# A change to a kernel

A Trainium2 kernel in Tile for eight cores. Each change is traced through the code before it is run; then its result is given, and at the end why.

## The inputs

From the reference program:

~~~python
kernel_name = 'mk_adaln_d1_jaxref_r8_c0fe92'
~~~

The reference program's inputs, by name, type and shape, before any split over the cores:

~~~text
L0_attn_hidden_states: bfloat16 [1, 2048, 512]
L0_attn_W_in: bfloat16 [2048, 512]
L0_attn_conv_w: bfloat16 [1024, 4]
L0_attn_conv_b: bfloat16 [1024]
L0_attn_Wx: bfloat16 [64, 1024]
L0_attn_dt_ln_w: bfloat16 [32]
L0_attn_b_ln_w: bfloat16 [16]
L0_attn_c_ln_w: bfloat16 [16]
L0_attn_Wdt: bfloat16 [1024, 32]
L0_attn_dt_bias: bfloat16 [1024]
L0_attn_A: bfloat16 [1024, 16]
L0_attn_D_param: bfloat16 [1024]
L0_attn_W_out: bfloat16 [512, 1024]
L0_ffn_W: bfloat16 [512, 512]
L0_ffn_b: bfloat16 [512]
L0_ffn_A: bfloat16 [512, 32]
L0_ffn_Bmat: bfloat16 [32, 512]
L0_ffn_LiMEs: bfloat16 [8, 32]
L0_c: bfloat16 [1, 512]
L0_wmod: bfloat16 [512, 3072]
~~~

## The kernel

This version passes the check below. Parts that the changes do not touch are left out, as marked.

~~~python
from concourse import mybir
import concourse.bass as bass
from concourse.libnrt import CoreAddress
from concourse.replica_groups import get_dma_mask_from_physical, logical_to_physical_core_id
AF = mybir.ActivationFunctionType
OP = mybir.AluOpType
AX = mybir.AxisListType
ET = mybir.EngineType
BF = mybir.dt.bfloat16
F32 = mybir.dt.float32
# ... lines 11 to 17 stand in the diff
        "L0_attn_conv_w": (SHARD, None),
        "L0_attn_conv_b": (SHARD,),
        "L0_attn_Wx": (None, SHARD),
        "L0_attn_Wdt": (SHARD, None),
# ... lines 22 to 24 left out
        "L0_attn_W_out": (SHARD, None),
        "L0_ffn_W": (SHARD, None),
        "L0_ffn_b": (SHARD,),
        "L0_ffn_Bmat": (None, SHARD),
    }
def kernel(tc, ins, outs):
    nc = tc.nc
    G = [list(range(8))]
    x = ins["L0_attn_hidden_states"]
    out = outs[0]
    pid = nc.partition_id()
    from contextlib import ExitStack
    with ExitStack() as es:
        cp = es.enter_context(tc.sbuf_pool(name="const", bufs=1))
        wk = es.enter_context(tc.sbuf_pool(name="work", bufs=2))
        big = es.enter_context(tc.sbuf_pool(name="big", bufs=1))
        rg = es.enter_context(tc.sbuf_pool(name="ring", bufs=3))
        ps = es.enter_context(tc.psum_pool(name="ps", bufs=3))
        psw = es.enter_context(tc.psum_pool(name="psw", bufs=2))
        psx = es.enter_context(tc.psum_pool(name="psx", bufs=1))
        psy = es.enter_context(tc.psum_pool(name="psy", bufs=1))
        es.enter_context(tc.manual_schedule(engines={ET.PE, ET.Activation, ET.DVE, ET.Pool, ET.SP}))
        def row(ap1d):
            return ap1d.unsqueeze(0)
        def col(ap1d):
            return ap1d.unsqueeze(1)
        cpx = es.enter_context(tc.sbuf_pool(name="xch", bufs=1))
        moda = cpx.tile([128, 8, 2], F32, name="moda")
        hfall = big.tile([128, N * 514], BF, name="hfall", tag="hs")
        hf = []
        hf2 = big.tile([128, 4096], BF, name="hf2")
        for c, (base, T) in enumerate(CHUNKS):
            v = hf2[:] if c == 2 else hfall[:, base * 4:(base + T) * 4]
            hf.append(v.rearrange("p (r k a t) -> p r k a t", r=8, k=4, a=2))
        rps = [cpx.tile([64, 8, T // 8], BF, name=f"rp{c}") for c, (b_, T) in enumerate(CHUNKS)]
        bcd = [nc.dram_tensor(f"bcd{c}", [64, 2, 8, T // 16], BF) for c, (b_, T) in enumerate(CHUNKS)]
        dts = [cpx.tile([32, 2, 8, T // 16], BF, name=f"dt{c}") for c, (b_, T) in enumerate(CHUNKS)]
        plA = cpx.tile([128, 8, 512], BF, name="plA")
        plB = cpx.tile([128, 8, 424], BF, name="plB")
        yrs = [cpx.tile([128, 8, 128], BF, name=f"yr{g}") for g in range(2)]
# ... lines 65 to 68 left out
        dsts += [[plA[:]], [yrs[0][:]], [yrs[1][:]], [mr[:]], [plB[:]]]
        XMOD, XH, XA, XN, XW, XY, XM = 0, (1, 2, 3), (4, 6, 8), (5, 7, 9), (10, 14), (11, 12), 13
        cm = tc.collective(replica_groups=G, shared_outs=[d for l in dsts for d in l], sems=len(dsts))
        cc = cm.__enter__()
        def xsend(i, *sends):
            inc = 0
            for dst, src, kw in sends:
# ... lines 76 to 82 stand in the diff
            nc.sync.dma_start(out=xt[g][off:off + To, :], in_=x[0, bass.ds(pid * To + base, To), :])
        cT = cp.tile([128, 4], BF, name="cT")
        nc.scalar.dma_start(out=cT[:], in_=ins["L0_c"][0, :].rearrange("(k p) -> p k", p=128))
        wm = ins["L0_wmod"].rearrange("(k p) m -> p k m", p=128)
        wmc = cp.tile([128, 2, 4, 128], BF, name="wmc")
        for j in range(2):
            nc.scalar.dma_start(out=wmc[:, j, :, :], in_=wm[:, :, bass.ds(pid * 128 + 1536 * j, 128)])
        W_in = ins["L0_attn_W_in"]
        wnat = cp.tile([128, 2, H], BF, name="wnat")
        for j in range(2):
            nc.sync.dma_start(out=wnat[:, j, :], in_=W_in[bass.ds(pid * DC + D * j, DC), :])
# ... lines 94 to 99 left out
        small = cp.tile([128, 4 + 1 + 1 + N], BF, name="small")
        nc.sync.dma_start(out=small[:, 0:4], in_=ins["L0_attn_conv_w"][:, :])
        nc.sync.dma_start(out=small[:, 4:5], in_=col(ins["L0_attn_conv_b"][:]))
        wx = cp.tile([64, DC], BF, name="wx")
        nc.sync.dma_start(out=wx[:], in_=ins["L0_attn_Wx"][:, :])
        nc.sync.dma_start(out=small[:, 5:6], in_=col(ins["L0_attn_D_param"][:]))
        nc.sync.dma_start(out=small[:, 6:6 + N], in_=ins["L0_attn_A"][:, :])
        wdt = cp.tile([128, R], BF, name="wdt")
        nc.sync.dma_start(out=wdt[:], in_=ins["L0_attn_Wdt"][:, :])
        dtb = cp.tile([1, DC], BF, name="dtb")
        nc.sync.dma_start(out=dtb[:], in_=row(ins["L0_attn_dt_bias"][:]))
        lnw = cp.tile([64, 1], BF, name="lnw")
# ... lines 112 to 118 stand in the diff
        nc.gpsimd.memset(blk[0:32, 0:32], 1.0 / 32)
        nc.gpsimd.memset(blk[0:32, 32:64], 0.0)
        nc.gpsimd.memset(blk[32:64, 0:32], 0.0)
        nc.gpsimd.affine_select(out=blk[32:64, 32:48], in_=blk[32:64, 32:48], compare_op=OP.is_ge, fill=0.0,
# ... lines 123 to 125 left out
        def ln_stats(src):
            st = wk.tile([128, 6], F32, name="bnst")
            nc.vector.bn_stats(st[:], src[:])
# ... lines 129 to 131 left out
            nc.vector.tensor_scalar(rs[:], mv[:, 1:2], 1e-5, None, OP.add)
            nc.gpsimd.tensor_tensor(rs[:], rs[:], mhalf[:, 0:1], OP.pow)
            return mv, rs
        def ln_apply(src, mv, rs, nb=1):
            xn = wk.tile([128, H], BF, name="xn")
            w = H // nb
            for b in range(nb):
                nc.vector.tensor_scalar(xn[:, b * w:(b + 1) * w], src[:, b * w:(b + 1) * w], mv[:, 0:1], rs[:],
                                        OP.subtract, OP.mult)
            return xn
        def transpose4(xn):
            p = ps.tile([128, 4, 128], BF, tag="m", name="ptr")
            for k in range(4):
                nc.tensor.transpose(p[:, k, :], xn[:, k * 128:(k + 1) * 128], ident[:])
            return p
# ... lines 147 to 152 stand in the diff
        nc.vector.memset(eps6[:], 1e-6)
        eps5 = cp.tile([128, 1], F32, name="eps5")
# ... lines 155 to 161 stand in the diff
            off = own[c][1]
            ho = wk.tile([128, 4, 2, To // 2], BF, name=f"ho{c}", bufs=1)
            nc.vector.tensor_copy(ho[:], p[:, :, off:off + To].rearrange("p k (t a) -> p k a t", a=2))
            return ho
        def hf_view(c, k):
            return hf[c][:, :, k, :, :].rearrange("p r a t -> p a r t")
        def h_send(c, ho):
            xsend(XH[c], (hf[c], ho[:], dict(repeat="R p k a t -> S p R k a t")))
        def warm(n):
            pwm = psw.tile([128, 512], F32, name="w")
            for i in range(n):
                nc.tensor.matmul(pwm[:], ident[:], ones[:], start=True, stop=True)
        warm(7)
# ... lines 175 to 178 left out
        pmod = ps.tile([128, 2], F32, tag="m", name="pmod")
# ... lines 180 to 184 left out
        xsend(XMOD, (moda[:], mown[:], dict(repeat="R p e -> S p R e")))
        warm(2)
        xn0 = ln_apply(xt[0], *st0)
        p0 = transpose4(xn0)
        ho0 = hf_out(0, p0)
        h_send(0, ho0)
# ... lines 191 to 205 stand in the diff
        for k in range(4):
            nc.vector.tensor_scalar(wT[:, 0, k, :], wTr[:, 0, k, :], ca1[:, k:k + 1], None, OP.mult)
        sab = cp.tile([128, 2, 4], BF, name="sab")
        nc.vector.tensor_copy(sab[:, 0, :], moda[:, 0:4, 0])
        nc.vector.tensor_tensor(sab[:, 1, :], moda[:, 0:4, 0], sab[:, 0, :], OP.subtract)
        bu = cp.tile([128, 2], F32, name="bu")
        def w_bias(j):
            pbu = ps.tile([128, 1], F32, tag="m", name="pbu")
            for i in range(8):
                nc.tensor.matmul(pbu[:], wTr[:, j, i % 4, :], sab[:, i // 4, i % 4:i % 4 + 1],
                                 start=(i == 0), stop=(i == 7))
            nc.vector.tensor_copy(bu[:, j:j + 1], pbu[:])
        p1 = transpose4(xn1)
        pwx = ps.tile([128, 64], BF, tag="m", name="ptr")
# ... lines 220 to 227 stand in the diff
        dconv = cp.tile([128, 4, 128], BF, name="dconv")
        for k in range(4):
            nc.gpsimd.tensor_scalar(dconv[:, k, :], identf[:], smf[:, k:k + 1], None, OP.mult)
        h_send(2, ho2)
        Af = smf[:, 6:6 + N]
# ... lines 233 to 302 stand in the diff
                          dict(rearrange="R p a S t -> S p R a t")))
        praws, sqs, pmss, rss, nrms = {}, {}, {}, {}, {}
        def ssm_sum(c):
            To = CHUNKS[c][1] // 8
            praws[c] = ps.tile([64, To], F32, tag="m", name="praw")
            for r in range(8):
                nc.tensor.matmul(praws[c][:], ident[0:64, 0:64], rps[c][:, r, :], start=(r == 0), stop=(r == 7))
        def ssm_raw(c):
            To = CHUNKS[c][1] // 8
            raw = wk.tile([64, To], F32, name=f"raw{c}", bufs=1)
            nc.vector.tensor_copy(raw[:], praws[c][:])
            praws[c] = raw
        def ssm_sq(c):
            sqs[c] = wk.tile([64, CHUNKS[c][1] // 8], BF, name=f"sq{c}", bufs=1)
            nc.scalar.activation(sqs[c][:], praws[c][:], AF.Square)
        def ssm_ms(c):
            To = CHUNKS[c][1] // 8
            pmss[c] = ps.tile([64, To], F32, tag="m", name="pms")
            nc.tensor.matmul(pmss[c][:], blk[:], sqs[c][:], start=True, stop=True)
        def ssm_rs(c):
            rss[c] = wk.tile([64, CHUNKS[c][1] // 8], F32, name=f"rs{c}", bufs=1)
            nc.scalar.activation(rss[c][:], pmss[c][:], AF.Ln, bias=eps6[:])
            nc.scalar.activation(rss[c][:], rss[c][:], AF.Exp, scale=-0.5)
        def ssm_nrm(c):
            nrms[c] = wk.tile([64, CHUNKS[c][1] // 8], BF, name=f"nrm{c}", bufs=1)
            nc.vector.scalar_tensor_tensor(out=nrms[c][:], in0=praws[c][:], scalar=lnwf[:], in1=rss[c][:],
                                           op0=OP.mult, op1=OP.mult)
        def ag_send(c):
            nv = nrms[c][:].rearrange("p (a t) -> p a t", a=2)
            kw = dict(repeat="R p a t -> S p a R t")
            xsend(XN[c], (bcd[c][:, :, :, :], nv, kw), (dts[c][:], nv[0:32], kw))
        deltas, dus, dss = {}, {}, {}
        def alloc_delta(c):
            T = CHUNKS[c][1]
            deltas[c] = big.tile([128, T], F32, name="delta", bufs=2)
            dus[c] = big.tile([128, T], BF, name="du", bufs=2)
# ... lines 339 to 363 stand in the diff
            nc.gpsimd.tensor_tensor(dss[c][:], deltas[c][:, 0:T // 2], deltas[c][:, T // 2:T], OP.add)
        steps = []
        for c, (base, T) in enumerate(CHUNKS):
            w = 1024 // T
# ... lines 368 to 374 stand in the diff
            c, n, w = steps[s]
            T = CHUNKS[c][1]
            t = rg.tile([128, w, T], BF, name=nm, bufs=bufs)
            nc.sync.dma_start(out=t[:], in_=bass.AP(bcd[c], (r0 + n) * T, [[0, 128], [T, w], [1, T]]))
            return t
        def A_b(s):
            bt_[s] = load_row(s, 32, "Bt", 4)
        def A_c(s):
            ct_[s] = load_row(s, 48, "Ct", 6)
        def A_bc(c):
            T = CHUNKS[c][1]
            bt = wk.tile([16, T // 2], BF, name="bt16", bufs=1)
            ct = wk.tile([16, T // 2], BF, name="ct16", bufs=1)
            nc.sync.dma_start(out=bt[:], in_=bass.AP(bcd[c], 32 * T, [[T, 16], [1, T // 2]]))
            nc.sync.dma_start(out=ct[:], in_=bass.AP(bcd[c], 48 * T, [[T, 16], [1, T // 2]]))
            btct[c] = (bt, ct)
        def B_exp(s):
            c, n, w = steps[s]
            T = CHUNKS[c][1]
            aeos[s] = rg.tile([128, w, T], BF, name="aeo", bufs=5)
            Ps[s] = rg.tile([128, w, T // 2], F32, name="P", bufs=4)
            for i in range(w):
                nc.scalar.activation(aeos[s][:, i, :], deltas[c][:], AF.Exp, scale=Af[:, n + i:n + i + 1])
            for i in range(w):
                nc.scalar.activation(Ps[s][:, i, :], dss[c][:], AF.Exp, scale=Af[:, n + i:n + i + 1])
        def C_b(s):
            c, n, w = steps[s]
            T = CHUNKS[c][1]
            bs[s] = rg.tile([128, w, T], BF, name="b", bufs=3)
            nc.vector.tensor_tensor(bs[s][:], dus[c][:].unsqueeze(1).to_broadcast([128, w, T]), bt_[s][:],
                                    OP.mult)
        def C_w(s):
            c, n, w = steps[s]
            T = CHUNKS[c][1]
            Tp = T // 2
            w2 = rg.tile([128, w, Tp], BF, name="w2", bufs=2)
            nc.vector.tensor_tensor(w2[:], aeos[s][:, :, Tp:T], bs[s][:, :, 0:Tp], OP.mult)
            ws[s] = psw.tile([128, w, Tp], F32, name="w")
            nc.tensor.matmul(ws[s][:], ident[:], bs[s][:, :, Tp:T], start=True, stop=False)
            nc.tensor.matmul(ws[s][:], ident[:], w2[:], start=False, stop=True)
        Sc = {}
        def D_scan(s):
            c, n, w = steps[s]
            Tp = CHUNKS[c][1] // 2
# ... lines 419 to 426 left out
            S = Sc[c]
# ... lines 428 to 430 left out
        def E_q(s):
            c, n, w = steps[s]
            Tp = CHUNKS[c][1] // 2
            qs[s] = rg.tile([128, w, Tp], BF, name="q", bufs=4)
            nc.vector.tensor_tensor(qs[s][:], aeos[s][:, :, 0:Tp], Sc[c][:, n:n + w, 0:Tp], OP.mult)
        def F_sc(s, eng):
            c, n, w = steps[s]
            T = CHUNKS[c][1]
            Tp = T // 2
            scs[s] = rg.tile([128, w, Tp], BF, name="sc", bufs=4)
            eng.tensor_tensor(scs[s][:], Sc[c][:, n:n + w, 1:Tp + 1], ct_[s][:, :, Tp:T], OP.mult)
        def F_qc(s, eng):
            c, n, w = steps[s]
            Tp = CHUNKS[c][1] // 2
            qcs[s] = rg.tile([128, w, Tp], BF, name="qc", bufs=4)
            eng.tensor_tensor(qcs[s][:], qs[s][:], ct_[s][:, :, 0:Tp], OP.mult)
        ys = {}
        dcbs = {}
        def cb_pre(c):
            Tp = CHUNKS[c][1] // 2
# ... lines 451 to 456 left out
        def cb_post(c):
            Tp = CHUNKS[c][1] // 2
            dcb = wk.tile([128, Tp], BF, name="dcb", bufs=1)
            nc.vector.tensor_tensor(dcb[:], dcbs[c][:], dus[c][:, 0:Tp], OP.mult)
            dcbs[c] = dcb
        def y_init(c):
            Tp = CHUNKS[c][1] // 2
            ys[c] = [psy.tile([128, Tp], F32, name=f"y{a}") for a in range(2)]
            for a in range(2):
                nc.tensor.matmul(ys[c][a][:], dD[:], us[c][:, a, :], start=True, stop=False)
            nc.tensor.matmul(ys[c][0][:], ident[:], dcbs[c][:], start=False, stop=False)
        def G_y(s):
            c, n, w = steps[s]
            for a, t in ((1, scs[s]), (0, qcs[s])):
                for i in range(w):
                    nc.tensor.matmul(ys[c][a][:], ident[:], t[:, i, :], start=False, stop=(n + i == N - 1))
        y2 = [big.tile([128, 1024], BF, name=f"y2_{g}", tag=f"y2_{g}") for g in range(2)]
        def y_out(c):
            base, T = CHUNKS[c]
            Tp = T // 2
            g, o = (0, base) if c < 2 else (1, 0)
            for a in ((0, 1) if c < 2 else (1, 0)):
                nc.vector.tensor_tensor(y2[g][:, o:o + T].rearrange("p (t a) -> p a t", a=2)[:, a, :], ys[c][a][:],
                                        gs_[c][:, a * Tp:(a + 1) * Tp], OP.mult)
        tw = {}
        pl = cp.tile([128, 936], BF, name="pl")
        nc.gpsimd.memset(pl[:, 800:936], 0.0)
        wk_bm = cp.tile([R, 64], F32, name="bmh")
# ... lines 485 to 491 stand in the diff
            tw["srep"] = srep
        def w_gate2():
            p = psw.tile([128, 2, 64], F32, tag="w", name="pg")
            for k in range(8):
                nc.tensor.matmul(p[:], tw["srep"][:, k, :], wmr[:, k % 4, :, :], start=(k == 0), stop=(k == 7))
            tw["pg"] = p
        def w_gate3():
            p = tw["pg"]
            pgs = wk.tile([128, 2, 64], F32, name="pgs", bufs=1)
            nc.vector.tensor_copy(pgs[:], p[:])
            sg = wk.tile([128, 2, 64], F32, name="gsg", bufs=1)
            nc.vector.tensor_scalar(sg[:], pgs[:], 0.0, 2.0, OP.is_ge, OP.mult)
            mag = wk.tile([128, 2, 64], F32, name="gmag", bufs=1)
            nc.vector.scalar_tensor_tensor(out=mag[:], in0=pgs[:], scalar=-1.0, in1=pgs[:], op0=OP.mult, op1=OP.max)
            nc.vector.tensor_scalar(mag[:], mag[:], 0.25, None, OP.max)
            go = wk.tile([128, 2, 64], F32, name="go", bufs=1)
            nc.vector.scalar_tensor_tensor(out=go[:], in0=sg[:], scalar=-1.0, in1=mag[:], op0=OP.add, op1=OP.mult)
            tw["go"] = go
# ... lines 510 to 516 stand in the diff
        def w_evict1():
            nc.vector.tensor_tensor(pl[:, 0:512].rearrange("p (k o) -> p k o", k=8), tw["p1"][:],
                                    tw["go"][:, 0:1, :].to_broadcast([128, 8, 64]), OP.mult)
        def w_trans2():
            p = psw.tile([128, 5, 64], BF, tag="w", name="ptr")
            for k in range(4):
                nc.tensor.transpose(p[:, k, :], wf_n[:, k * 128:(k + 1) * 128], ident[0:64, 0:64])
            nc.tensor.transpose(p[0:R, 4, 0:8], li[:], ident[0:8, 0:8])
            tw["p2"] = p
        def w_evict2():
            go, p = tw["go"], tw["p2"]
            nc.vector.tensor_tensor(pl[:, 512:768].rearrange("p (k o) -> p k o", k=4), p[:, 0:4, :],
                                    go[:, 1:2, :].to_broadcast([128, 4, 64]), OP.mult)
# ... lines 530 to 535 stand in the diff
            nc.gpsimd.tensor_copy(pl[0:1, 928:936], bro[:, 0:8])
        def w_send(i):
            if i == 0:
                xsend(XW[0], (plA[:], pl[:, 0:512], dict(repeat="R p f -> S p R f")))
            else:
                xsend(XW[1], (plB[:], pl[:, 512:936], dict(repeat="R p f -> S p R f")))
# ... lines 542 to 545 left out
        bms = plB[0:R, :, 352:416]
        brow8 = plB[0:1, 0, 416:424]
        x1s = [cp.tile([128, H], F32, name=f"x1_{g}") for g in range(2)]
        zts = [cp.tile([R, 128], BF, name=f"zt_{g}") for g in range(2)]
        mx = cp.tile([128, 2], F32, name="mx")
# ... lines 551 to 560 stand in the diff
                nc.tensor.matmul(tt[g]["X"][:], ident[:], xt[g][:], start=True, stop=False)
            for r in range(lo, hi):
                nc.tensor.matmul(tt[g]["X"][:], yrs[g][:, r, :], woT[:, r, :, :], start=False, stop=(r == 7))
        def t_ln1(g):
            X = tt[g]["X"]
            st = wk.tile([128, 6], F32, name="bnst")
            nc.vector.bn_stats(st[:], X[:])
            mv = wk.tile([128, 2], F32, name="bnmv")
            nc.vector.bn_aggr(mv[:], st[:])
# ... lines 570 to 576 stand in the diff
            pt = []
            for h in range(2):
                p = ps.tile([128, 2, 128], BF, tag="m", name="ptr")
# ... lines 580 to 582 left out
            tt[g]["pt"] = pt
        def t_mod(g):
            pt = tt[g]["pt"]
            hT = [wk.tile([128, 128], BF, name=f"hT{g}_{k}", bufs=1) for k in range(4)]
            for k in range(4):
                if g == 0 or k < 2:
                    nc.scalar.activation(hT[k][:], pt[k], AF.Identity, scale=tw["cb"][:, k:k + 1],
                                         bias=moda[:, k, 1:2])
                else:
# ... lines 592 to 597 stand in the diff
            for k in range(4):
                nc.tensor.matmul(pz[:], fa[:, k, :], hT[k][:], start=(k == 0), stop=(k == 3))
            pa = ps.tile([64, 16], F32, tag="m", name="pa")
# ... lines 601 to 603 left out
            nc.tensor.matmul(pa[:, 0:8], ones[0:1, 0:64], brow8, start=False, stop=True)
            tt[g]["pa"] = pa
            nc.scalar.copy(zts[g][:], pz[:])
        def t_anchor(g):
            pa = tt[g]["pa"]
            nc.tensor.matmul(pa[:, 8:16], zts[g][:].rearrange("p (t a) -> p a t", a=2)[:, 1, :], tw["liT"][:],
                             start=True, stop=True)
            nc.vector.tensor_reduce(mx[64 * g:64 * g + 64, :], pa[:].rearrange("p (s e) -> p s e", s=2), axis=AX.X,
                                    op=OP.max, apply_absolute_value=True)
            nc.vector.tensor_copy(hsl[64 * g:64 * g + 64, :], pa[:])
        def t_h(g, lo=0, hi=5):
            hT = tt[g]["hT"]
            if lo == 0:
                tt[g]["F"] = (psx if g == 0 else psw).tile([128, 512], F32, name=("x" if g == 0 else "w"))
            for k in range(lo, min(hi, 4)):
                nc.tensor.matmul(tt[g]["F"][:], hT[k][:], wfT[:, k, :, :], start=(k == 0), stop=False)
# ... lines 620 to 686 stand in the diff
        def at(s, f, *a):
            bg[s].append(lambda: f(*a))
# ... lines 689 to 736 stand in the diff
            at(s0 + 1, cb_post, c)
# ... lines 738 to 781 stand in the diff
        t_send(1)
        warm(4)
        t_oproj(1, 0, 8)
        t_ln1(1)
        t_ln2(1)
        t_mod(1)
        t_z(1)
        t_anchor(1)
        xsend(XM, (mr[:], mx[:], dict(repeat="R p e -> S p R e")))
        cm.__exit__(None, None, None)
        of = big.tile([128, 2, 8, H], BF, name="of", tag="hs")
# ... lines 793 to 796 left out
        t_h(1, 0, 2)
        gm = wk.tile([128, 2], F32, name="gm")
        nc.vector.tensor_reduce(gm[:], mr[:].rearrange("p r e -> p e r"), axis=AX.X, op=OP.max)
        pm = ps.tile([2, 128], F32, tag="m", name="pm")
        nc.tensor.transpose(pm[:], gm[:], identf[:])
        t_h(1, 2, 4)
        m1 = wk.tile([2, 1], F32, name="m1")
        nc.vector.tensor_reduce(m1[:], pm[:], axis=AX.X, op=OP.max)
        md = wk.tile([2, 2], F32, name="md")
        nc.vector.tensor_scalar(md[:], identf[0:2, 0:2], m1[:], None, OP.mult)
        pb = ps.tile([128, 2], F32, tag="m", name="pb")
        nc.tensor.matmul(pb[:], onesf[:], md[:], start=True, stop=True)
        t_h(1, 4, 5)
# ... lines 810 to 854 left out
        def store(g, ranks, src):
            for c, (base, T) in enumerate(CHUNKS):
# ... lines 857 to 860 left out
                dst = out[0, base:base + T, :].rearrange("(r t) h -> t r h", r=8)
                eng = nc.sync if off == 0 else nc.scalar
                eng.dma_start(out=dst[:, ranks[0]:ranks[1], :], in_=src[off:off + To])
        for arm in tc.SwitchCoreId([ET.Pool, ET.SP, ET.Activation]):
            rank = arm.logical % 8
            phys = [logical_to_physical_core_id(arm.logical - rank + r, arm.node_id_4) for r in range(8)]
            if rank:
                to = CoreAddress.from_physical(phys[0])
                for g in range(2):
                    cc2.remote_dma(of[:, g, rank, :], ob[g][:], remote_sem=cc2.sems[2 * g + rank // 4], pid=to.pnc,
# ... lines 871 to 880 left out
~~~

## The check

Each version is built for the chip and then run in the instruction-level simulator with its race detector on. The run must end, and the outputs must be finite and agree with the reference within bounds. A version can fail by a data race, a semaphore race, a deadlock, NaN or inf, wrong values, a read of memory that it has not written, or a refusal by the build. The simulator fills memory that was never written with NaN and refuses most reads of bytes that still belong to an earlier tile. Tile gives a tile its slot at its first write; tiles of one tag take their slots in the order in which the code first writes them, while other ready work may be reordered; a deadlock over slots is found when the kernel is built.

## Change 1, to the kernel above

~~~diff
--- before.py
+++ after.py
@@ -11,7 +11,8 @@
 H, D, N, R, L = 512, 1024, 16, 32, 2048
 NCORE = 8
 DC = D // NCORE
-CHUNKS = [(0, 512), (512, 512), (1024, 1024)]
+CHUNKS = [(0, 256), (256, 768), (1024, 1024)]
+BLK = [256, 384, 512]
 SHARD = ("core_a", "core_b", "hbm")
 def input_shard_spec():
     return {
@@ -76,7 +77,7 @@
                 inc += cc.remote_dma_broadcast_einops(dst, src, remote_sem=cc.sems[i], **kw)
             cc.wait_inc(cc.sems[i], inc, acquire=dsts[i])
         xt = [cp.tile([128, H], BF, name=f"xt{g}") for g in range(2)]
-        own = [(0, 0), (0, 64), (1, 0)]
+        own = [(0, 0), (0, 32), (1, 0)]
         for c, (base, T) in enumerate(CHUNKS):
             To = T // NCORE
             g, off = own[c]
@@ -112,7 +113,7 @@
         nc.gpsimd.dma_start(out=lnw[0:32, :], in_=col(ins["L0_attn_dt_ln_w"][:]))
         nc.gpsimd.dma_start(out=lnw[32:48, :], in_=col(ins["L0_attn_b_ln_w"][:]))
         nc.gpsimd.dma_start(out=lnw[48:64, :], in_=col(ins["L0_attn_c_ln_w"][:]))
-        mhalf = cp.tile([128, 128], F32, name="mhalf")
+        mhalf = cp.tile([128, 1], F32, name="mhalf")
         nc.gpsimd.memset(mhalf[:], -0.5)
         blk = cp.tile([64, 64], BF, name="blk")
         nc.gpsimd.memset(blk[:], 1.0 / 16)
@@ -147,6 +148,22 @@
         nc.scalar.preload_act_table_set("silu_and_others")
         ce = cp.tile([128, 4], F32, name="ce")
         nc.scalar.activation(ce[:], cT[:], AF.Silu)
+        wo_n = cp.tile([64, D], BF, name="wo_n")
+        wf_n = cp.tile([64, H], BF, name="wf_n")
+        wmr = cp.tile([128, 4, 2, 64], BF, name="wmr")
+        fa = cp.tile([128, 4, R], BF, name="fa")
+        bro = cp.tile([1, 64], BF, name="bro")
+        bmo = cp.tile([R, 64], BF, name="bmo")
+        li = cp.tile([8, R], BF, name="li")
+        nc.scalar.dma_start(out=wmr[:, :, 0, :], in_=wm[:, :, bass.ds(pid * 64 + 2 * H, 64)])
+        nc.scalar.dma_start(out=wmr[:, :, 1, :], in_=wm[:, :, bass.ds(pid * 64 + 5 * H, 64)])
+        nc.scalar.dma_start(out=wo_n[:], in_=ins["L0_attn_W_out"][:, :])
+        nc.scalar.dma_start(out=wf_n[:], in_=ins["L0_ffn_W"][:, :])
+        nc.scalar.dma_start(out=li[:], in_=ins["L0_ffn_LiMEs"][:, :])
+        def tail_loads():
+            nc.sync.dma_start(out=fa[:], in_=ins["L0_ffn_A"].rearrange("(k p) d -> p k d", p=128))
+            nc.sync.dma_start(out=bro[:], in_=row(ins["L0_ffn_b"][:]))
+            nc.sync.dma_start(out=bmo[:], in_=ins["L0_ffn_Bmat"][:, :])
         ones = cp.tile([128, 512], BF, name="ones")
         nc.vector.memset(ones[:], 1.0)
         eps6 = cp.tile([64, 1], F32, name="eps6")
@@ -155,7 +172,7 @@
         nc.vector.memset(eps5[:], 1e-5)
         upre = big.tile([128, 2, 2 + L // 2], BF, name="upre")
         nc.vector.memset(upre[:, :, 0:2], 0.0)
-        S_tiles = [hfall[:, 4096:4096 + N * 258].rearrange("p (n t) -> p n t", n=N), big.tile([128, N, 258], BF, name="S1", tag="Sb")]
+        S_tiles = [hfall[:, 4096:4096 + N * 130].rearrange("p (n t) -> p n t", n=N), big.tile([128, N, 386], BF, name="S1", tag="Sb")]
         nc.vector.memset(S_tiles[0][:, :, 0:1], 0.0)
         def hf_out(c, p):
             To = CHUNKS[c][1] // NCORE
@@ -191,15 +208,17 @@
         ho1 = hf_out(1, p0)
         h_send(1, ho1)
         wTr = cp.tile([128, 2, 4, 128], BF, name="wTr")
-        def w_in(j):
+        def w_in(j, copy):
             p = ps.tile([128, 4, 128], BF, tag="m", name="ptr")
             for k in range(4):
                 nc.tensor.transpose(p[:, k, :], wnat[:, j, k * 128:(k + 1) * 128], ident[:])
-            nc.scalar.copy(wTr[:, j, :, :], p[:])
-        w_in(0)
+            copy(wTr[:, j, :, :], p[:])
+        w_in(0, nc.scalar.copy)
         xn1 = ln_apply(xt[1], *st1)
         smf = cp.tile([128, 6 + N], F32, name="smf")
         nc.vector.tensor_copy(smf[:], small[:, 0:6 + N])
+        ncb = cp.tile([128, 1], F32, name="ncb")
+        nc.vector.tensor_scalar(ncb[:], small[:, 4:5], -1.0, None, OP.mult)
         ca1 = cp.tile([128, 4], F32, name="ca1")
         nc.vector.tensor_scalar(ca1[:], moda[:, 4:8, 0], 1.0, None, OP.add)
         wT = cp.tile([128, 2, 4, 128], BF, name="wT")
@@ -220,8 +239,6 @@
         nc.tensor.transpose(pwx[:], wx[:], ident[0:64, 0:64])
         wxT = cp.tile([128, 64], BF, name="wxT")
         nc.scalar.copy(wxT[:], pwx[:])
-        warm(3)
-        w_bias(0)
         ho2 = hf_out(2, p1)
         lnwf = cp.tile([64, 1], F32, name="lnwf")
         nc.vector.tensor_copy(lnwf[:], lnw[:])
@@ -233,70 +250,65 @@
         dD = cp.tile([128, 128], BF, name="dD")
         nc.gpsimd.tensor_scalar(dD[:], identf[:], smf[:, 5:6], None, OP.mult)
         wdtT = cp.tile([R, DC], BF, name="wdtT")
-        wo_n = cp.tile([64, D], BF, name="wo_n")
-        wf_n = cp.tile([64, H], BF, name="wf_n")
-        wmr = cp.tile([128, 4, 2, 64], BF, name="wmr")
-        fa = cp.tile([128, 4, R], BF, name="fa")
-        bro = cp.tile([1, 64], BF, name="bro")
-        bmo = cp.tile([R, 64], BF, name="bmo")
-        li = cp.tile([8, R], BF, name="li")
-        def tail_loads():
-            nc.gpsimd.memset(wmr[:, 0, 0, 0:1], 0.0)
-            nc.sync.dma_start(out=wmr[:, :, 0, :], in_=wm[:, :, bass.ds(pid * 64 + 2 * H, 64)])
-            nc.sync.dma_start(out=wmr[:, :, 1, :], in_=wm[:, :, bass.ds(pid * 64 + 5 * H, 64)])
-            nc.sync.dma_start(out=wo_n[:], in_=ins["L0_attn_W_out"][:, :])
-            nc.sync.dma_start(out=wf_n[:], in_=ins["L0_ffn_W"][:, :])
-            nc.sync.dma_start(out=fa[:], in_=ins["L0_ffn_A"].rearrange("(k p) d -> p k d", p=128))
-            nc.sync.dma_start(out=bro[:], in_=row(ins["L0_ffn_b"][:]))
-            nc.sync.dma_start(out=bmo[:], in_=ins["L0_ffn_Bmat"][:, :])
-            nc.sync.dma_start(out=li[:], in_=ins["L0_ffn_LiMEs"][:, :])
         us = [big.tile([128, 2, T // 2], BF, name=f"u{c}") for c, (b_, T) in enumerate(CHUNKS)]
         gs_ = [big.tile([128, T], BF, name=f"g{c}") for c, (b_, T) in enumerate(CHUNKS)]
         pps = [big.tile([64, T], BF, name=f"pp{c}", tag=("pp" if c < 1 else f"pp{c}")) for c, (b_, T) in enumerate(CHUNKS)]
         def inproj(c, j, b, pool=None):
-            p = psx.tile([128, 512], F32, name="x") if pool is psx else ps.tile([128, 512], F32, tag="m", name="pu")
+            B = BLK[c]
+            p = psx.tile([128, B], F32, name="x") if pool is psx else ps.tile([128, B], F32, tag="m", name="pu")
             for k in range(4):
                 v = hf_view(c, k)
-                if CHUNKS[c][1] > 512:
+                if c:
                     v = v[:, b, :, :]
                 nc.tensor.matmul(p[:], wT[:, j, k, :], v, start=(k == 0), stop=(k == 3))
             return p
         def u_evict(c, b, p, eng="act"):
             base, T = CHUNKS[c]
             Tp, pb = T // 2, base // 2
-            if T == 512:
-                nc.scalar.activation(upre[:, :, 2 + pb:2 + pb + Tp], p[:].rearrange("p (a t) -> p a t", a=2),
-                                     AF.Identity, bias=bu[:, 0:1])
+            if c == 0:
+                dst, src = upre[:, :, 2:2 + Tp], p[:].rearrange("p (a t) -> p a t", a=2)
             else:
-                if eng == "act":
-                    nc.scalar.activation(upre[:, b, 2 + pb:2 + pb + Tp], p[:], AF.Identity, bias=bu[:, 0:1])
-                else:
-                    nc.vector.tensor_scalar(upre[:, b, 2 + pb:2 + pb + Tp], p[:], bu[:, 0:1], None, OP.add)
-        def conv(c, a):
+                dst, src = upre[:, b, 2 + pb:2 + pb + Tp], p[:]
+            if eng == "act":
+                nc.scalar.activation(dst, src, AF.Identity, bias=bu[:, 0:1])
+            else:
+                nc.vector.tensor_scalar(dst, src, bu[:, 0:1], None, OP.add)
+        def conv(c, a, pool=None):
             base, T = CHUNKS[c]
             Tp = T // 2
             q = 2 + base // 2
             E, O = upre[:, 0, :], upre[:, 1, :]
             taps = [[(0, O, -2), (1, E, -1), (2, O, -1), (3, E, 0)],
                     [(0, E, -1), (1, O, -1), (2, E, 0), (3, O, 0)]]
-            p = ps.tile([128, Tp], F32, tag="m", name="pc")
+            p = psx.tile([128, Tp], F32, name="x") if pool is psx else ps.tile([128, Tp], F32, tag="m", name="pc")
             for i, (k, s, d) in enumerate(taps[a]):
                 nc.tensor.matmul(p[:], dconv[:, k, :], s[:, q + d:q + d + Tp], start=(i == 0), stop=(i == 3))
             return p
         def u_silu(c, a, p):
             nc.scalar.activation(us[c][:, a, :], p[:], AF.Silu, bias=smf[:, 4:5])
+        ues = {}
+        def u_exp(c, a, p):
+            ues[a] = wk.tile([128, CHUNKS[c][1] // 2], F32, name="ue", tag="t2k", bufs=3)
+            nc.scalar.activation(ues[a][:], p[:], AF.Exp, scale=-1.0, bias=ncb[:])
+        def u_fin(c, a, p):
+            e = ues[a]
+            nc.vector.tensor_scalar(e[:], e[:], 1e30, 1.0, OP.min, OP.add)
+            nc.vector.reciprocal(e[:], e[:])
+            nc.vector.scalar_tensor_tensor(out=us[c][:, a, :], in0=p[:], scalar=smf[:, 4:5], in1=e[:],
+                                           op0=OP.add, op1=OP.mult)
         def g_silu(c, b, p):
-            nc.scalar.activation(gs_[c][:, b * 512:(b + 1) * 512], p[:], AF.Silu, bias=bu[:, 1:2])
+            B = BLK[c]
+            nc.scalar.activation(gs_[c][:, b * B:(b + 1) * B], p[:], AF.Silu, bias=bu[:, 1:2])
         def ssm_partial(c, eng):
-            T = CHUNKS[c][1]
+            T, B = CHUNKS[c][1], BLK[c]
             uf = us[c][:].rearrange("p a t -> p (a t)")
-            for b in range(T // 512):
-                p = ps.tile([64, 512], F32, tag="m", name="pss")
-                nc.tensor.matmul(p[:], wxT[:], uf[:, b * 512:(b + 1) * 512], start=True, stop=True)
+            for b in range(T // B):
+                p = ps.tile([64, B], F32, tag="m", name="pss")
+                nc.tensor.matmul(p[:], wxT[:], uf[:, b * B:(b + 1) * B], start=True, stop=True)
                 if eng == "act":
-                    nc.scalar.copy(pps[c][:, b * 512:(b + 1) * 512], p[:])
+                    nc.scalar.copy(pps[c][:, b * B:(b + 1) * B], p[:])
                 else:
-                    nc.vector.tensor_copy(pps[c][:, b * 512:(b + 1) * 512], p[:])
+                    nc.vector.tensor_copy(pps[c][:, b * B:(b + 1) * B], p[:])
         def a2a_send(c):
             xsend(XA[c], (rps[c][:].rearrange("p r (a t) -> p r a t", a=2),
                           pps[c][:].rearrange("p (a s t) -> p a s t", a=2, s=8),
@@ -339,25 +351,26 @@
             dss[c] = big.tile([128, T // 2], F32, name="dsum", bufs=2)
         zp_ = {}
         def dt_proj(c, b):
+            B = BLK[c]
             dtf = dts[c][:].rearrange("p a r t -> p (a r t)")
-            p = ps.tile([128, 512], F32, tag="m", name="pz")
-            nc.tensor.matmul(p[:], dtb[:], ones[0:1, :], start=True, stop=False)
-            nc.tensor.matmul(p[:], wdtT[:], dtf[:, b * 512:(b + 1) * 512], start=False, stop=True)
+            p = ps.tile([128, B], F32, tag="m", name="pz")
+            nc.tensor.matmul(p[:], dtb[:], ones[0:1, 0:B], start=True, stop=False)
+            nc.tensor.matmul(p[:], wdtT[:], dtf[:, b * B:(b + 1) * B], start=False, stop=True)
             zp_[c, b] = [p, None]
         def softplus(c, b):
             p = zp_[c, b][0]
-            t = wk.tile([128, 512], F32, name="spt", tag="t2k", bufs=2)
+            t = wk.tile([128, BLK[c]], F32, name="spt", tag="t2k", bufs=3)
             nc.scalar.activation(t[:], p[:], AF.Abs)
             nc.scalar.activation(t[:], t[:], AF.Exp, scale=-1.0)
             nc.scalar.activation(t[:], t[:], AF.Ln, bias=1.0)
             zp_[c, b][1] = t
         def mk_delta(c, b):
             p, t = zp_[c, b]
-            sl = slice(b * 512, (b + 1) * 512)
+            sl = slice(b * BLK[c], (b + 1) * BLK[c])
             nc.vector.scalar_tensor_tensor(out=deltas[c][:, sl], in0=p[:], scalar=0.0, in1=t[:],
                                            op0=OP.max, op1=OP.add)
         def mk_du(c, b, eng):
-            sl = slice(b * 512, (b + 1) * 512)
+            sl = slice(b * BLK[c], (b + 1) * BLK[c])
             eng.tensor_tensor(dus[c][:, sl], deltas[c][:, sl], us[c][:].rearrange("p a t -> p (a t)")[:, sl], OP.mult)
         def mk_ds(c):
             T = CHUNKS[c][1]
@@ -368,7 +381,7 @@
             for n in range(0, N, w):
                 steps.append((c, n, w))
         NS = len(steps)
-        first = [0, 8, 16]
+        first = [0, 4, 20]
         bt_, ct_, aeos, Ps, bs, ws, qs, qcs, scs = {}, {}, {}, {}, {}, {}, {}, {}, {}
         btct = {}
         def load_row(s, r0, nm, bufs):
@@ -485,7 +498,7 @@
         def w_gate1():
             slo = cp.tile([128, 4], F32, name="slo")
             nc.vector.tensor_tensor(slo[:], ce[:], scv[:], OP.subtract)
-            srep = wk.tile([128, 8, 128], BF, name="srep", tag="t2k", bufs=2)
+            srep = wk.tile([128, 8, 128], BF, name="srep", tag="t2k", bufs=3)
             for k in range(4):
                 nc.vector.tensor_scalar(srep[:, k, :], ones[:, 0:128], ce[:, k:k + 1], None, OP.mult)
                 nc.vector.tensor_scalar(srep[:, 4 + k, :], ones[:, 0:128], slo[:, k:k + 1], None, OP.mult)
@@ -510,7 +523,7 @@
             tw["cb"] = cp.tile([128, 4], F32, name="cb1")
             nc.vector.tensor_scalar(tw["cb"][:], moda[:, 4:8, 1], 1.0, None, OP.add)
         def w_trans1():
-            p = psx.tile([128, 8, 64], BF, tag="x", name="ptr")
+            p = psw.tile([128, 8, 64], BF, tag="w", name="ptr")
             for k in range(8):
                 nc.tensor.transpose(p[:, k, :], wo_n[:, k * 128:(k + 1) * 128], ident[0:64, 0:64])
             tw["p1"] = p
@@ -530,6 +543,8 @@
             nc.vector.tensor_copy(pl[:, 768:800].rearrange("p (k o) -> p k o", k=4), p[:, 0:4, 0:8])
             tw["liT"] = cp.tile([R, 8], BF, name="liT")
             nc.vector.tensor_copy(tw["liT"][:], p[0:R, 4, 0:8])
+        def w_evict3():
+            go = tw["go"]
             nc.gpsimd.tensor_tensor(pl[0:1, 800:864], bro[:], go[0:1, 1, :], OP.mult)
             nc.gpsimd.tensor_scalar(wk_bm[:], bmo[:], 0.5, None, OP.mult)
             nc.gpsimd.tensor_tensor(pl[0:R, 864:928], wk_bm[:], go[0:R, 1, :], OP.mult)
@@ -551,10 +566,12 @@
         hsl = cp.tile([128, 16], F32, name="hsl")
         tt = [{}, {}]
         def t_send(g):
-            nblk = 2 if g == 0 else 1
-            xsend(XY[g], (yrs[g][:].rearrange("p r (b t) -> p r b t", b=nblk),
-                          y2[g][:].rearrange("p (b s t) -> p b s t", b=nblk, s=8),
-                          dict(rearrange="R p b S t -> S p R b t")))
+            kw = dict(rearrange="R p S t -> S p R t")
+            if g == 0:
+                xsend(XY[0], (yrs[0][:, :, 0:32], y2[0][:, 0:256].rearrange("p (s t) -> p s t", s=8), kw),
+                      (yrs[0][:, :, 32:128], y2[0][:, 256:1024].rearrange("p (s t) -> p s t", s=8), kw))
+            else:
+                xsend(XY[1], (yrs[1][:], y2[1][:].rearrange("p (s t) -> p s t", s=8), kw))
         def t_oproj(g, lo, hi):
             if lo == 0:
                 tt[g]["X"] = (psx if g == 0 else psw).tile([128, 512], F32, name=("x" if g == 0 else "w"))
@@ -570,7 +587,6 @@
             rs = wk.tile([128, 1], F32, name="bnrs")
             nc.scalar.activation(rs[:], mv[:, 1:2], AF.Ln, bias=eps5[:])
             nc.scalar.activation(rs[:], rs[:], AF.Exp, scale=-0.5)
-            nc.scalar.copy(x1s[g][:], X[:])
             tt[g]["st"] = (mv, rs)
         def t_ln2(g):
             xn = ln_apply(tt[g]["X"], *tt[g]["st"], nb=2)
@@ -592,6 +608,7 @@
                     nc.vector.tensor_scalar(hT[k][:], pt[k], tw["cb"][:, k:k + 1], moda[:, k, 1:2],
                                             OP.mult, OP.add)
             tt[g]["hT"] = hT
+            nc.scalar.copy(x1s[g][:], tt[g]["X"][:])
         def t_z(g):
             hT = tt[g]["hT"]
             pz = ps.tile([R, 128], F32, tag="m", name="pzt")
@@ -620,67 +637,64 @@
             if hi == 5:
                 nc.tensor.matmul(tt[g]["F"][:], ones[0:1, 0:128], brow, start=False, stop=False)
         p = inproj(0, 0, 0)
+        w_bias(0)
         u_evict(0, 0, p)
-        tail_loads()
-        w_in(1)
-        warm(2)
+        w_in(1, nc.vector.tensor_copy)
+        for k in range(4):
+            nc.vector.tensor_scalar(wT[:, 1, k, :], wTr[:, 1, k, :], ca1[:, k:k + 1], None, OP.mult)
         pc = [conv(0, a) for a in range(2)]
         for a in range(2):
             u_silu(0, a, pc[a])
-        p = inproj(1, 0, 0)
-        u_evict(1, 0, p)
-        w_gate1()
+        w_bias(1)
+        p = inproj(0, 1, 0, psx)
+        g_silu(0, 0, p)
+        nc.scalar.preload_act_table_set("natural_log_exp_and_others")
         ssm_partial(0, "dve")
         a2a_send(0)
-        for k in range(4):
-            nc.vector.tensor_scalar(wT[:, 1, k, :], wTr[:, 1, k, :], ca1[:, k:k + 1], None, OP.mult)
-        w_bias(1)
-        pc = [conv(1, a) for a in range(2)]
-        for a in range(2):
-            u_silu(1, a, pc[a])
+        for b in range(2):
+            u_evict(1, b, inproj(1, 0, b), "dve")
+        w_gate1()
         ssm_sum(0)
         ssm_sq(0)
-        nc.scalar.preload_act_table_set("natural_log_exp_and_others")
         ssm_ms(0)
         ssm_rs(0)
         ssm_nrm(0)
         ag_send(0)
-        ssm_partial(1, "dve")
-        a2a_send(1)
-        for b in range(2):
-            u_evict(2, b, inproj(2, 0, b, (psx, None)[b]), "dve")
         pwd = ps.tile([R, DC], BF, tag="m", name="ptr")
         nc.tensor.transpose(pwd[:], wdt[:], ident[:])
         nc.scalar.copy(wdtT[:], pwd[:])
+        pc = [conv(1, a, (psx, None)[a]) for a in range(2)]
         w_gate2()
         w_gate3()
         w_trans1()
-        w_trans2()
-        w_evict1()
-        w_evict2()
         A_b(0)
         A_c(0)
         A_b(1)
         A_bc(0)
-        for s in range(1, 3):
+        for s in range(1, 4):
             A_c(s)
-            A_b(s + 1)
+            if s < 3:
+                A_b(s + 1)
+        tail_loads()
         alloc_delta(0)
         dt_proj(0, 0)
         softplus(0, 0)
-        ssm_sum(1)
-        ssm_sq(1)
-        ssm_ms(1)
+        for a in range(2):
+            u_exp(1, a, pc[a])
+        w_evict1()
+        w_trans2()
         mk_delta(0, 0)
         mk_ds(0)
         mk_du(0, 0, nc.vector)
         B_exp(0)
         C_b(0)
+        u_fin(1, 0, pc[0])
         C_w(0)
+        u_fin(1, 1, pc[1])
+        ssm_partial(1, "dve")
+        a2a_send(1)
         C_b(1)
-        ssm_rs(1)
-        ssm_nrm(1)
-        ag_send(1)
+        w_evict2()
         B_exp(1)
         B_exp(2)
         bg = {s: [] for s in range(NS + 3)}
@@ -689,48 +703,61 @@
         held = {}
         def hold(key, f, *a):
             held[key] = f(*a)
+        at(1, ssm_sum, 1)
+        at(1, ssm_sq, 1)
+        at(1, ssm_ms, 1)
+        at(1, ssm_rs, 1)
+        at(1, ssm_nrm, 1)
+        at(1, ag_send, 1)
+        for f, i in ((A_b, 4), (A_bc, 1), (A_c, 4), (A_b, 5)):
+            at(1, f, i)
+        for b in range(2):
+            at(b, lambda b=b: u_evict(2, b, inproj(2, 0, b), "dve"))
         at(2, alloc_delta, 1)
-        at(2, dt_proj, 1, 0)
-        at(2, softplus, 1, 0)
-        at(3, mk_delta, 1, 0)
+        for b in range(2):
+            at(2, dt_proj, 1, b)
+            at(2, softplus, 1, b)
+            at(3, mk_delta, 1, b)
         at(3, mk_ds, 1)
-        at(4, mk_du, 1, 0, nc.gpsimd)
+        for b in range(2):
+            at(3, mk_du, 1, b, nc.vector)
         for a in range(2):
-            at(2, lambda a=a: hold(("c", a), conv, 2, a))
-        at(2, lambda: hold("g1", inproj, 1, 1, 0, psx))
+            at(5, lambda a=a: hold(("c", a), conv, 2, a))
+        at(5, lambda: hold("g1", inproj, 1, 1, 0, psx))
         def visit():
             nc.scalar.preload_act_table_set("silu_and_others")
             u_silu(2, 0, held["c", 0])
-            p = inproj(0, 1, 0)
+            p = inproj(1, 1, 1)
             u_silu(2, 1, held["c", 1])
             g_silu(1, 0, held["g1"])
-            g_silu(0, 0, p)
+            g_silu(1, 1, p)
             nc.scalar.preload_act_table_set("natural_log_exp_and_others")
-        at(3, visit)
-        at(4, ssm_partial, 2, "dve")
-        at(5, a2a_send, 2)
-        at(6, ssm_sum, 2)
-        at(7, ssm_sq, 2)
-        at(7, ssm_ms, 2)
-        at(8, ssm_rs, 2)
-        at(9, ssm_nrm, 2)
-        at(9, ag_send, 2)
-        at(11, alloc_delta, 2)
+        at(6, visit)
+        at(7, ssm_partial, 2, "act")
+        at(7, a2a_send, 2)
+        at(9, ssm_sum, 2)
+        at(10, ssm_sq, 2)
+        at(10, ssm_ms, 2)
+        at(11, ssm_rs, 2)
+        at(12, ssm_nrm, 2)
+        at(12, ag_send, 2)
+        at(14, alloc_delta, 2)
         for b in range(2):
-            at(11, dt_proj, 2, b)
-            at(11 + b, softplus, 2, b)
-            at(12 + b, mk_delta, 2, b)
-        at(13, mk_ds, 2)
+            at(14, dt_proj, 2, b)
+            at(14 + b, softplus, 2, b)
+            at(15 + b, mk_delta, 2, b)
+        at(16, mk_ds, 2)
         for b in range(2):
-            at(13, mk_du, 2, b, (nc.vector, nc.gpsimd)[b])
-        at(6, w_send, 0)
-        at(12, w_send, 1)
+            at(17, mk_du, 2, b, nc.gpsimd)
+        at(4, w_evict3)
+        at(8, w_send, 0)
+        at(18, w_send, 1)
         def last_gates():
             nc.scalar.preload_act_table_set("silu_and_others")
             for b in range(2):
                 g_silu(2, b, inproj(2, 1, b))
             nc.scalar.preload_act_table_set("natural_log_exp_and_others")
-        at(29, last_gates)
+        at(33, last_gates)
         for c in range(3):
             s0 = first[c]
             at(s0, cb_pre, c)
@@ -738,44 +765,60 @@
             if c:
                 at(s0 + 2, y_out, c - 1)
             at(s0 + 2, y_init, c)
-        at(19, t_send, 0)
-        at(21, t_oproj, 0, 0, 4)
-        at(22, t_oproj, 0, 4, 8)
-        at(23, t_ln1, 0)
-        at(24, t_ln2, 0)
-        at(25, t_mod, 0)
-        at(26, t_z, 0)
-        at(27, t_anchor, 0)
-        at(27, t_h, 0)
+        at(23, t_send, 0)
+        at(25, t_oproj, 0, 0, 4)
+        at(26, t_oproj, 0, 4, 8)
+        at(27, t_ln1, 0)
+        at(28, t_ln2, 0)
+        at(29, t_mod, 0)
+        at(30, t_z, 0)
+        at(31, t_anchor, 0)
+        at(31, t_h, 0)
         for s in range(NS):
-            if s + 4 < NS:
+            if 2 <= s < NS - 4:
                 A_b(s + 4)
-            if s + 3 < NS:
+            if 2 <= s < NS - 3:
                 A_c(s + 3)
-            if s + 4 in first:
+            if s and s + 4 in first:
                 A_bc(steps[s + 4][0])
             D_scan(s)
             if s == NS - 1:
+                F_sc(s, nc.gpsimd)
+                E_q(s)
+                F_qc(s, nc.vector)
+                E_q(s - 1)
                 F_qc(s - 1, nc.vector)
-                F_sc(s, nc.vector)
+                G_y(s - 2)
+                break
             if s == 0:
                 C_w(1)
+            if s == 3:
+                E_q(s)
             for f in bg[s]:
                 f()
-            if s + 3 < NS:
-                B_exp(s + 3)
-            if s + 2 < NS:
-                C_b(s + 2)
-            E_q(s)
-            if s + 2 < NS:
-                C_w(s + 2)
-            if s < NS - 1:
-                F_sc(s, nc.gpsimd)
+            lead = {0: [3], 1: [], 2: [], 3: [4, 5, 6]}.get(s, [s + 3])
+            for i in lead:
+                if i < NS:
+                    B_exp(i)
+            ahead = {2: [], 3: [4, 5]}.get(s, [s + 2])
+            if s == 3:
+                for i in ahead:
+                    C_b(i)
+                    C_w(i)
+            else:
+                for i in ahead:
+                    if i < NS:
+                        C_b(i)
+                if s < NS - 2:
+                    E_q(s)
+                for i in ahead:
+                    if i < NS:
+                        C_w(i)
+            F_sc(s, nc.gpsimd)
             if s < NS - 2:
                 F_qc(s, nc.gpsimd)
             if s >= 2:
                 G_y(s - 2)
-        F_qc(NS - 1, nc.vector)
         G_y(NS - 2)
         G_y(NS - 1)
         y_out(2)
~~~

### Trace

1. Hunks in order.
 - CHUNKS becomes 256/768/1024, with BLK 256/384/512; `own[1]` offset 64→32; mhalf shrinks to one column.
 - Weight tiles and their loads move up, most to `nc.scalar`; `tail_loads` keeps fa, bro, bmo.
 - S_tiles strides become 130 and 386. `w_in` takes a copy engine; `ncb` is new; `w_bias(0)` moves.
 - inproj, g_silu, ssm_partial, dt_proj, softplus, mk_delta and mk_du use BLK; `u_exp`/`u_fin` are new; tag t2k goes to 3 slots.
 - `first` is [0, 4, 20]; w_trans1 moves from psx to psw; w_evict3 is split off; t_send(0) makes two sends; the x1s copy moves to t_mod.
 - The prologue, `bg` table, step loop and tail are reordered.

2. Step counts. `w = 1024 // T` gives 4, 1, 1. With N=16 that is 4+16+16 = 36 steps, so `first = [0, 4, 20]` fits. Ring tiles hold w·T = 1024, 768, 1024 elements, never above the old maximum. A `ws` tile is 4·128, 384 or 512 fp32, at most one 2 KiB bank.

3. hfall views. hf[0] is elements 0:1024 and hf[1] is 1024:4096, where 8·4·2·48 = 3072 matches. S_tiles[0] is 4096:6176, inside 8224. Chunk 0 needs 129 columns of 130, chunk 1 needs 385 of 386. The choice of `Sc[c]` and the carry between chunks are in left-out lines. The last reads of hf[1], `inproj(1, 1, 0)` at bg[5] and `inproj(1, 1, 1)` in bg[6], precede any chunk 2 scan at step 20.

4. Block order. For c=0 the matmul takes the whole (a r t) view, 2·8·16 = 256 columns. For c=1, `v[:, b, :, :]` is 8·48 = 384. u_evict writes upre 2:130, then 130:514, then 514:1026. conv(1) reads from 128 through 513, all written by u_evict(0) and both u_evict(1) calls before it. conv(2) at bg[5] follows u_evict(2, b) at bg[0] and bg[1].

5. Is u_fin's value right? `u_exp` gives exp(-p - b) through ncb = -b. `u_fin` clamps it at 1e30, adds 1, inverts it and multiplies by p + b, which is silu. The clamp also turns an infinite exponential into a finite one. PSUM supplies only in0, so the one-PSUM-input rule of the Trainium skill's PSUM page holds.

6. t2k slots, first-write order: srep, spt(0,0), ue0, ue1, spt(1,0), spt(1,1), and so on. ue1 needs srep released: w_gate2 comes before. spt(1,0) needs spt(0,0): mk_delta(0,0) comes before. spt(1,1) needs ue0: `u_fin(1, 0, pc[0])` is in the prologue. No release lies later in program order than the write needing it.

7. psw slots (2): pg, p1, p2, ws0, ws1, ws2. p2 follows w_gate3's read of pg. ws0 follows w_evict1; `C_w(1)` follows w_evict2. C_w(2) follows D_scan(0), C_w(3) follows D_scan(1). At s=3, C_w(4) and C_w(5) run after D_scan(2) and D_scan(3). The psx order is inproj(0,1,0), conv(1,0), g1, X(0), F(0), and each is consumed before the next; X(0)'s moved x1s copy at bg[29] precedes t_h(0) at bg[31].

8. ps tag m (3 slots), held tiles. In the prologue conv(1,1) is held over pz, then u_fin(1,1) frees it before the second pss. In bg[1]: cb_pre(0) may hold one m tile X until cb_post, while praw and pms come and go and then `inproj(2, 0, 1)` asks for a fourth. Could that be a cycle, with u_evict on DVE ahead of cb_post? ssm_rs has released pms and ssm_nrm praw by then, and slots come from a free pool, so X need not be the one reused. cb_pre's body is left out. At bg[5], X(1), conv(2,0) and conv(2,1) make three; cb_post frees X before visit's inproj.

9. Loads. Bt has 4 slots: 0–3 in the prologue, 4 and 5 in bg[1] after C_b(0) and C_b(1), then 6 on from s=2 by `A_b(s + 4)`. Bt(6) reuses slot 2, read by C_b(2) at s=0. Bt(7) follows C_b(3) at s=1. Ct has 6: 0–3, 4 in bg[1], 5 on from s=2; Ct(6) at s=3 follows F_qc(0). A_bc(1) follows cb_pre(0)'s use of bt16; `s and s + 4 in first` then fires only at s=16, after ag_send(2) at bg[12]. Nothing is loaded twice or missed.

10. Step loop. B_exp: 0–2, then 3 at s=0, 4–6 at s=3, 7 at s=4. mk_delta(1, b) and mk_ds(1) are in bg[3], before that lead, and mk_du(1) precedes C_b(4). aeo (5): index 6 needs 1, read by E_q(1). P (4): index 6 needs 2, read by D_scan(2). Middle: mk_ds(2) at bg[16] precedes B_exp(20) at s=17; mk_du(2) at bg[17] precedes C_b(20) at s=18.

11. Tail. At s=34 E_q and F_qc are skipped; at s=35 `E_q(s - 1)` and `F_qc(s - 1, nc.vector)` make them before G_y(34). G_y covers 33, 34, 35. The `break` skips bg[35], where no printed `at` puts anything. last_gates is at 33, before y_out(2).

12. Accumulators. G_y(3) runs at s=5; y_out(0) and y_init(1) at bg[6]; G_y(4) after. G_y(19) runs at s=21, y_out(1) at bg[22], t_send(0) at bg[23]. gs_[0] and gs_[1] are complete by then.

13. t_send(0): 8·32 = 256 and 8·96 = 768 columns go to yrs columns 0:32 and 32:128, matching `own` offsets 0 and 32. xsend sums both increments into one wait.

14. Weight path. wo_n, wf_n, wmr and li are written before w_gate2 and w_trans1. bro and bmo are loaded before w_evict3 at bg[4], and w_send(1) at bg[18] follows it. mhalf is read in the printed code only as `mhalf[:, 0:1]`.

15. Space. S1 grows 16·128·2 = 4096 bytes, t2k 2048, and mhalf gives back 480: about 5.6 KB. The total cannot be formed with the left-out tiles; the printed ones come near the limit, without showing an excess.

16. Forecast: no fault found. The riskiest access is the extra m tile of `inproj(2, 0, 1)` in bg[1], closed by ssm_nrm's and ssm_rs's earlier reads; space and the unseen cb_pre remain as doubt. A pass is expected.

Verdict before the run: it passes the check (chance of passing: 73 in 100).

### Result

The version passed the check.

## Why change 1 passed

A near version produced NaN or inf:

~~~text
concourse.bass_interp.WorkerFailure: Worker process crashed during simulation: 1 (exit code 1), 2 (exit code 1), 3 (exit code 1), 4 (exit code 1), 5 (exit code 1), 6 (exit code 1), 7 (exit code 1), 8 (exit code 1)
Worker 1 raised bass_rust.NonfiniteError: bcd1 has 98304 nan elements, 100%
(The other workers' errors are in this exception's `raised`, and on stderr.)
~~~

From that version to this one:

~~~diff
--- before.py
+++ after.py
@@ -710,4 +710,6 @@
         at(1, ssm_nrm, 1)
         at(1, ag_send, 1)
+        for f, i in ((A_b, 4), (A_bc, 1), (A_c, 4), (A_b, 5)):
+            at(1, f, i)
         for b in range(2):
             at(b, lambda b=b: u_evict(2, b, inproj(2, 0, b), "dve"))
@@ -774,9 +776,9 @@
         at(31, t_h, 0)
         for s in range(NS):
-            if s + 4 < NS:
+            if 2 <= s < NS - 4:
                 A_b(s + 4)
-            if 4 <= s + 3 < NS:
+            if 2 <= s < NS - 3:
                 A_c(s + 3)
-            if s + 4 in first:
+            if s and s + 4 in first:
                 A_bc(steps[s + 4][0])
             D_scan(s)
~~~

The easiest place to break was the first read of `bcd1`. Chunk 1 now starts at step 4 (`first = [0, 4, 20]`), while its `ag_send` sits in `bg[1]`, which runs after the loads at the head of a step.

The near version loaded too soon. At s=0, `if s + 4 < NS:` issued `A_b(4)` and `if s + 4 in first:` issued `A_bc(1)`. At s=1 the loop head issued `A_b(5)` and `A_c(4)`, still ahead of `ag_send(1)`. The message names `bcd1` as wholly NaN, which fits a read of DRAM not yet filled. `bcd1` has 64·2·8·48 = 49152 elements; 98304 is 128·768, the elements that a load such as `A_b(4)` reads, one row repeated over 128 partitions.

The deciding rule: `wait_inc` as called here only declares a count and holds no engine, and of the reads and writes of the `acquire=` buffers only this core's later ones wait for it. Loads written before `ag_send(1)` do not wait for its count.

Here `for f, i in ((A_b, 4), (A_bc, 1), (A_c, 4), (A_b, 5)):` puts these four after `at(1, ag_send, 1)`. The loop guards `2 <= s` and `s and` keep the early ones out. Chunk 2 is safe: `ag_send(2)` is in `bg[12]`, and its loads begin at s=16.

On a chip. No chip run of this version is shown, and a pass in the simulator leaves that open.

The trace in hindsight. The forecast was right. Step 9 came nearest: it recounted the moved loads and found none missing or doubled. It tested chunk 2 against `ag_send(2)`, but never said that the four loads in `bg[1]` stand after `ag_send(1)`, the order the near version lacked. Step 16 named "the extra m tile" as the riskiest access instead.



Steps 3, 8 and 9 leaned on left-out lines: the choice of `Sc[c]`, and what `cb_pre` holds and reads. Step 15's "the printed ones come near the limit" was stated without a sum; its growth, 4096 + 2048 − 480 = 5664 bytes, leaves out the 32 bytes of the new `ncb`, and "about 5.6 KB" still holds. The pass settles both open doubts, space and a slot cycle through `cb_pre`, for the build.

To carry over. When a change makes a chunk of a software-pipelined loop start earlier, check for each prefetch that it is written after the send whose `wait_inc` acquires its source, since a read written before that call does not wait for the data.
